# A change to a kernel

A Trainium2 kernel in Tile. Each change is traced through the code before it is run; then its result is given, and at the end why.

## The kernel

This version passes the check below. Parts that the changes do not touch are left out, as marked.

~~~python
from contextlib import ExitStack
import concourse.bass as bass
import concourse.tile as tile
from concourse import mybir
from concourse.bass import ts
from concourse.masks import make_causal_mask, make_identity
from concourse._compat import with_exitstack
F32 = mybir.dt.float32
BF16 = mybir.dt.bfloat16
AF = mybir.ActivationFunctionType
ALU = mybir.AluOpType
AX = mybir.AxisListType
# ... lines 13 to 36 left out
):
    nc = tc.nc
    B, T, D = x.shape
    HD = W1.shape[1]
    P = 128
    hd = D // H
    scale = float(hd) ** -0.5
    TB = 512
    NTT = TB // P
    NHALF = T // TB
    NC = D // P
# ... lines 48 to 50 left out
    NQ = HD // D
    HB = D // 2
    RING = 9
    const = ctx.enter_context(tc.tile_pool(name="const", bufs=1))
    wp = ctx.enter_context(tc.tile_pool(name="wp", bufs=RING))
    kvp = ctx.enter_context(tc.tile_pool(name="kvp", bufs=3))
    act = ctx.enter_context(tc.tile_pool(name="act", bufs=2))
    xrp = ctx.enter_context(tc.tile_pool(name="xrp", bufs=1))
    pp = ctx.enter_context(tc.tile_pool(name="pp", bufs=1))
    rowp = ctx.enter_context(tc.tile_pool(name="rowp", bufs=1))
    tmp = ctx.enter_context(tc.tile_pool(name="tmp", bufs=2))
    small = ctx.enter_context(tc.tile_pool(name="small", bufs=2))
    kept = ctx.enter_context(tc.tile_pool(name="kept", bufs=1, space=bass.MemoryType.DRAM))
    ps_st = ctx.enter_context(tc.tile_pool(name="ps_st", bufs=1, space=PSUM))
    ps_po = ctx.enter_context(tc.tile_pool(name="ps_po", bufs=1, space=PSUM))
    ps_l = ctx.enter_context(tc.tile_pool(name="ps_l", bufs=1, space=PSUM))
    ctx.enter_context(tc.manual_schedule())
    blocks = [(b, h) for b in range(B) for h in range(NHALF)]
    NB = len(blocks)
    now = {"PE": 0.0, "DVE": 0.0, "ACT": 0.0, "POOL": 0.0}
    written, left = {}, {}
    shape = [None]
    pool_spans = []
    NEVER = float("inf")
# ... lines 75 to 78 left out
    def due(reads=(), writes=()):
        t = 0.0
        for k in reads:
            t = max(t, written.get(k, 0.0))
        for k in writes:
            t = max(t, left.get(k, 0.0))
        return t
    def note(engine, ns, reads=(), writes=(), port=False):
        start = max(now[engine], due(reads, writes))
# ... lines 88 to 90 left out
        now[engine] = end
# ... lines 92 to 94 left out
        for k in reads:
            left[k] = max(left.get(k, 0.0), end + SYNC)
        for k in writes:
            written[k] = end + SYNC
        return end
    def note_pe(ns, form, reads=(), writes=()):
        now["PE"] = max(now["PE"], due(reads, writes))
        if shape[0] != form:
            shape[0] = form
            now["PE"] += SWITCH
        note("PE", ns, reads)
        spent[0] += ns
        for k in writes:
            written[k] = now["PE"] + PIPE
# ... lines 109 to 116 left out
    def sooner(reads, writes, dve, act):
        t = due(reads, writes)
        return "DVE" if max(now["DVE"], t) + dve <= max(now["ACT"], t) + act else "ACT"
    margin = [1500]
    def either(out, a, b, op, reads, writes):
# ... lines 122 to 126 left out
        if max(now["DVE"], t) + on_dve + margin[0] < max(now["POOL"], t) + on_pool:
# ... lines 128 to 135 left out
    def bank_at():
        free = [left.get(("l", i), 0.0) for i in range(3) if not live[i]]
        return min(free, default=NEVER)
    def lin_bank():
        i = min(
            (i for i in range(3) if not live[i]),
            key=lambda i: left.get(("l", i), 0.0),
# ... lines 143 to 145 left out
    def copy_out(dst, bank, src, writes=(), last=True):
        key = ("l", bank)
        if sooner([key], writes, 690, 585) == "DVE":
            nc.vector.tensor_copy(dst, src)
            note("DVE", 690, [key], writes)
        else:
            nc.scalar.copy(dst, src)
            note_act(585, None, [key], writes)
        live[bank] = not last
    def combine_out(out, bank, src, other, reads=(), writes=(), op=ALU.add, last=True):
        nc.vector.tensor_tensor(out, src, other, op)
        note("DVE", 690, [("l", bank), *reads], writes)
        live[bank] = not last
    def matmul(ps, lhsT, rhs, start, stop, reads=(), bank=None):
        for j in range(HPG):
            r = slice(j * hd, (j + 1) * hd)
            nc.tensor.matmul(
                ps[r, :], lhsT[:, r], rhs, start=start, stop=stop, skip_group_check=True
            )
        n = 1
        for d in rhs.shape[1:]:
            n *= d
        note_pe(2 * COLUMN * n, "columns", reads, [] if bank is None else [("l", bank)])
    MM = 853
    TR = 108
    def rows_of(w, i, k):
        r0 = (i * NC + k) * P
        return w[r0 : r0 + P, :]
    def quarter(w, i, kh, fh):
        r0, f0 = kh * HB, i * D + fh * HB
        if w is W2:
            r0, f0 = kh * (HD // 2) + i * HB, fh * HB
        return w[r0 : r0 + HB, f0 : f0 + HB].rearrange("(k p) n -> p k n", p=P)
    def mlp_steps(n):
        return [("u", n, i) for i in range(NQ)] + [("d", n, part) for part in range(4)]
    plan = {
        -1: [("mod", 1), ("turn",), ("mod", 0), ("sums", "k", 0), ("at", 0)]
        + [("load_xa", 1), ("sums", "q", 0), ("k", 0), ("norm_a", 1), ("q", 0), ("columns",)]
        + [("sums", "v", 0), ("at", 1), ("v", 0)],
# ... lines 185 to 217 stand in the diff
    def source_of(step):
        kind = step[0]
        if kind == "u":
            return W1, step[-1]
        if kind == "proj":
            return Wproj, 0
        return column_source[kind]
    ORDER = ("A11", "A12", "S2", "S1", "S3", "S4", "A22")
    DOWN_ORDER = (("A11", "S1"), ("S4", "A12"), ("S2",), ("S3", "A22"))
    AT = {"A11": (0, 0), "A12": (1, 0), "A22": (1, 1)}
    FULL = {"A11": (0, 0), "A12": (1, 0), "A21": (0, 1), "A22": (1, 1)}
    RAW = ((0, 0), (1, 0), (0, 1), (1, 1))
    GATES = {"a": (2, bproj), "m": (5, None)}
    def raw_step(step):
        return step[0] in ("k", "q", "v") and step[1] == 0
    def pieces_of(step):
        kind = step[0]
        if kind == "mod" and step[1] < 2:
            return []
        if kind == "mod":
            return [(Wada, step[1], kh, fh) for kh, fh in RAW]
        if kind == "gates":
            return [(Wada, GATES[step[1]][0], kh, fh) for kh, fh in RAW]
        if kind == "beside":
            return pieces_of(step[1])
        if kind == "proj" and step[1] not in plain_proj:
            return [(Wproj, 0, *AT[a]) if a in AT else (Wproj, 0, a) for a in ORDER]
        if kind == "proj":
            return [(Wproj, 0, k) for k in range(NC)]
        if kind == "d":
            return [
                (W2, i, *AT[a]) if a in AT else (W2, i, a)
                for a in DOWN_ORDER[step[2]]
                for i in range(NQ)
# ... lines 252 to 260 left out
    order = [at for w in range(-1, NB + 1) for step in plan[w] for at in pieces_of(step)]
    costs = {"at": 16 * TR, "mt": 16 * TR, "gates": 4 * MM, "mod": 4 * MM}
    costs["at"] = 0
    costs.update({kind: 14 * MM for kind in ("k", "q", "v", "u", "proj")})
    def planned_time(w):
        parts = sum(8 * MM * len(DOWN_ORDER[step[2]]) for step in plan[w] if step[0] == "d")
        return parts + sum(costs.get(step[0], 0) for step in plan[w])
    ring, used, taken = [], set(), [0]
    queue_free = [0.0]
    def fetch(upto=NEVER):
        while len(ring) < min(len(order), upto) and (len(ring) < RING or len(ring) - RING in used):
# ... lines 272 to 276 left out
            w = wp.tile([P, D], F32, tag="w", name=f"w_{i}")
            if len(at) == 4:
                nc.sync.dma_start(w.rearrange("p (k n) -> p k n", n=HB), quarter(*at))
            elif is_sum:
# ... lines 281 to 284 left out
            queue_free[0] = max(queue_free[0], now["PE"]) + 450
# ... lines 286 to 303 left out
    def row_tile(name):
        return tmp.tile([P, NTT, D], F32, tag="hat", name=name, bufs=1)
    def load_x(n):
        b, h = blocks[n]
# ... lines 308 to 321 left out
    for i in (1, 0):
        ada[i] = act.tile([P, NC, TB], F32, tag="hT", name=f"ada_{i}", bufs=NQ)
        for kh in range(2):
            nc.sync.dma_start(
                ada[i][:, 2 * kh : 2 * kh + 2, :],
                Wada[kh * HB : (kh + 1) * HB, i * D : (i + 1) * D].rearrange("(k p) n -> p k n", p=P),
            )
    cond_act = tmp.tile([P, TB], F32, tag="top", name="cond_act", bufs=1)[:B, :]
# ... lines 330 to 334 left out
    for some in row_sets:
        count = sum(n for _, n in some)
# ... lines 337 to 377 left out
    def modulation(i):
        at = [] if i in ada else take(4)
# ... lines 380 to 398 left out
        flat = small.tile([P, P], F32, tag="flat", name=f"flat_{i}", bufs=1)
# ... lines 400 to 407 left out
        if i in NORMS:
# ... lines 409 to 413 left out
            nc.vector.scalar_tensor_tensor(gain, grown, 1.0, spread(o_g), ALU.add, ALU.mult)
            nc.vector.scalar_tensor_tensor(shift, grown, 1.0, spread(o_b), ALU.add, ALU.mult)
            nc.vector.tensor_tensor(shift, shift, spread(O_BADA + shift_at * NC), ALU.add)
# ... lines 417 to 427 left out
    def gates(kind):
        i, bias = GATES[kind]
        at = take(4)
        part = {kf: halves(j) for kf, j in zip(RAW, at)}
        b_gate = tmp.tile([P, D], F32, tag="y", name=f"b_gate_{kind}")[:B, :]
        nc.sync.dma_start(b_gate, bada[i * D : (i + 1) * D].unsqueeze(0).to_broadcast([B, D]))
        if bias is not None:
            b_out = tmp.tile([P, D], F32, tag="y", name=f"b_out_{kind}")[:B, :]
            nc.sync.dma_start(b_out, bias.unsqueeze(0).to_broadcast([B, D]))
# ... lines 437 to 455 left out
        for name, row in made:
            kept_rows[name] = kept.tile([B, D], F32, tag=f"kept_{name}", name=f"kept_{name}")
            nc.sync.dma_start(kept_rows[name], row)
    def gate_broadcasts(b, kind):
        for name in [name for name in (f"g{kind}", f"gb{kind}") if name in kept_rows]:
            row = rowp.tile([P, D], F32, tag=f"row{name}", name=f"row_{name}_{b}")
            nc.sync.dma_start(row, kept_rows[name][b : b + 1, :].to_broadcast([P, D]))
# ... lines 463 to 465 left out
        at = sum(1 for other in jobs if other[2]) if first else len(jobs)
        jobs.insert(at, (job, reads, first))
    def run_jobs(everything=False):
        while jobs and (
            everything or (now["DVE"] <= now["PE"] and due(jobs[0][1]) <= now["PE"])
# ... lines 471 to 473 left out
    def run_transfers(everything=False):
        while transfers and (
            everything or max(queue_free[0], transfers[0][0]) <= now["PE"]
        ):
            ready, transfer = transfers.pop(0)
            queue_free[0] = max(queue_free[0], now["PE"], ready) + 700
            transfer()
    pool_jobs = []
    def run_pool_jobs(everything=False):
        while pool_jobs and (
            everything or (now["POOL"] <= now["PE"] and due(pool_jobs[0][1]) <= now["PE"])
# ... lines 485 to 493 left out
    def run_excursions(limit=None):
        n = len(excursions) if limit is None else min(limit, len(excursions))
        for _ in range(n):
            excursions.pop(0)[0]()
    def hurry():
        while jobs and due(jobs[0][1]) <= now["PE"] + 500:
            jobs.pop(0)[0]()
        while excursions and due(excursions[0][1]) <= now["PE"] + 500:
            excursions.pop(0)[0]()
    hats, last_rows = {}, []
    def normalize(tiles, key, sources):
        for t in range(NTT):
            written["hat", key, t] = NEVER
# ... lines 507 to 510 left out
        def statistics(t):
            st = small.tile([P, nc.vector.BN_STATS_DIM], F32, tag="st", name=f"st_{key}_{t}")
# ... lines 513 to 525 left out
        def apply():
            rows = row_tile(f"xh_{key}") if key[0] == "m" else None
            for t, xt in enumerate(tiles):
                xh = xt if rows is None else rows[:, t, :]
                if key == "a0" and t % 2:
                    nc.vector.tensor_scalar(
                        xh, xt, rstd[:, t : t + 1], offset[:, t : t + 1], ALU.mult, ALU.add
# ... lines 533 to 543 left out
    def normalize_tile(xt, key, t, source):
        mv = small.tile([P, 2], F32, tag="mv1", name=f"mv_{key}_{t}")
        rstd = small.tile([P, 1], F32, tag="rstd1", name=f"rstd_{key}_{t}")
        offset = small.tile([P, 1], F32, tag="offset1", name=f"offset_{key}_{t}")
        st = small.tile([P, nc.vector.BN_STATS_DIM], F32, tag="st", name=f"st_{key}_{t}")
# ... lines 549 to 555 left out
        written["hat", key, t] = NEVER
# ... lines 557 to 575 left out
    def turn_rows(key, tiles, xm):
        squares = xm.rearrange("p c (j r) -> p (c j) r", r=P)
        there = kept.tile([D, TB], F32, tag=f"turned_{int(key[1:]) % 2}", name=f"turned_{key}")
        def turn(t):
# ... lines 580 to 583 left out
            if t == NTT - 1:
                ready = now["DVE"] + SYNC
                for a in range(P // SQ):
                    transfers.append((ready, lambda a=a: put(a)))
                transfers.append((ready + 5000, get))
# ... lines 589 to 593 left out
        def get():
            nc.sync.dma_start(xm, there.rearrange("(c p) n -> p c n", p=P))
            written["spread", key] = queue_free[0] + 5000
        written["spread", key] = NEVER
        for t in range(NTT):
            add_job(lambda t=t: turn(t), [("hat", key, t)])
    def modulated(key, gain, shift, b, guards):
        for t in ("B11", "B21", "B22", "T1", "T2", "T3", "T4"):
            written[key, t] = NEVER
# ... lines 603 to 619 left out
        at = {t: (key, t) for t in part}
# ... lines 621 to 624 left out
        for c in range(NC):
# ... lines 626 to 629 left out
            elif turned is None:
# ... lines 631 to 641 left out
            writes = [at["B11"], at["T1"]] if c < 2 else [at["B21"], at["B22"]]
            cost = 500 if rows_turned else 770
            on_dve = sooner([held], writes, cost, 780) == "DVE" if turned is None else c % 2
            if on_dve:
                nc.vector.tensor_scalar(
                    xm[:, c, :], from_ps, gain[:, c, b : b + 1], shift[:, c, b : b + 1],
                    ALU.mult, ALU.add,
                )
                note("DVE", cost, [held], writes, port=rows_turned)
            else:
                nc.scalar.activation(
                    xm[:, c, :], from_ps, AF.Identity,
                    bias=shift[:, c, b : b + 1], scale=gain[:, c, b : b + 1],
                )
                note_act(780, None, [held], writes)
            if turned is None and not rows_turned:
                live[bank] = False
            if c == 1:
                nc.vector.tensor_tensor(part["T1"], part["T1"], part["B11"], ALU.subtract)
                note("DVE", 700, [at["B11"], at["T1"]], [at["T1"]], port=True)
        nc.vector.tensor_tensor(part["T2"], part["B22"], part["T1"], ALU.subtract)
        note("DVE", 700, [at["B22"], at["T1"]], [at["T2"]], port=True)
        for out, a, b in (("T3", "T2", "B11"), ("T4", "B21", "T2")):
            if turned is None:
                either(part[out], part[a], part[b], ALU.subtract, [at[a], at[b]], [at[out]])
            else:
                nc.vector.tensor_tensor(part[out], part[a], part[b], ALU.subtract)
                note("DVE", 700, [at[a], at[b]], [at[out]], port=True)
    def accumulate(pairs, reads=(), close=True):
        yield reads, [BANK]
        bank = lin_bank()
        for i, (lhsT, rhs) in enumerate(pairs):
            if i:
                yield [], []
            matmul(banks[bank], lhsT, rhs, i == 0, close and i == len(pairs) - 1, reads, bank)
        return bank
    qTs, kTs, vs = {}, {}, {}
    projected, valued = set(), set()
    xm_of, hTs, hidden = {}, {}, set()
    SUMS = (("S1", "A21", "A22", ALU.add), ("S2", "S1", "A11", ALU.subtract),
            ("S3", "A11", "A21", ALU.subtract), ("S4", "A12", "S2", ALU.subtract))
    LABEL = {id(Wqkv): "qkv", id(W1): "up", id(W2): "down", id(Wproj): "proj"}
    def keep(w, i, a, piece):
        at = kept.tile([P, D], F32, tag=f"kept_{LABEL[id(w)]}_{i}_{a}", name=f"kept_{LABEL[id(w)]}_{i}_{a}")
        kept_sums[id(w), i, a] = at
        nc.sync.dma_start(at, piece)
    def weight_sums(step, part):
        w, i = source_of(step)
        stage = act.tile([P, NC, TB], F32, tag="hT", name=f"sums_{step[0]}_{i}", bufs=NQ)
        got = {"A11": part[0, 0], "A12": part[1, 0], "A21": part[0, 1], "A22": part[1, 1]}
        for j, (out, a, b, op) in enumerate(SUMS):
            got[out] = stage[:, j, :].rearrange("p (k n) -> p k n", n=HB)
            nc.gpsimd.tensor_tensor(got[out], got[a], got[b], op)
            keys = [("sums", *step, x) for x in (a, b)]
            note("POOL", 1290, keys, [("sums", *step, out)])
            keep(w, i, out, stage[:, j, :])
        return got
    IN_PLACE = (("A22", "A21", "A22", ALU.add, "S1"), ("A21", "A11", "A21", ALU.subtract, "S3"),
                ("A11", "A22", "A11", ALU.subtract, "S2"), ("A12", "A12", "A11", ALU.subtract, "S4"))
    def preparation():
        todo = [(Wproj, 0)] + [(w, i) for w in (W1, W2) for i in range(NQ)]
        loaded = []
        def load(w, i):
            stage = act.tile([P, NC, TB], F32, tag="hT", name=f"prep_{LABEL[id(w)]}_{i}", bufs=NQ)
            got = {}
            for j, kf in enumerate(RAW):
                a = next(a for a in ("A11", "A12", "A21", "A22") if FULL[a] == kf)
                got[a] = stage[:, j, :]
                nc.sync.dma_start(got[a].rearrange("p (k n) -> p k n", n=HB), quarter(w, i, *kf))
            loaded.append((w, i, got, now["PE"] + 12000))
        load(*todo.pop(0))
        while loaded:
            if todo:
                load(*todo.pop(0))
            w, i, got, ready = loaded.pop(0)
            if (w is W2, i) == (True, 0):
                written["prepared up"] = 0.0
# ... lines 719 to 724 left out
    def run_preparation(everything=False):
        while prepared[0] is not None:
            if not everything and (
                now["PE"] < prepared[0][1] or min(now["POOL"], now["DVE"]) > now["PE"]
# ... lines 729 to 732 left out
            except StopIteration:
                prepared[0] = None
                written["prepared"] = 0.0
    summed = {}
    def sum_weights(step):
        at = take(4)
# ... lines 739 to 743 left out
    def strassen(step, x, dest, target, row, done, put=None, after={}):
        name = "_".join(map(str, step))
# ... lines 746 to 753 left out
        def product(a, t, bank=None):
            start = bank is None
            reads = [(x, t)] + ([("sums", *step, a)] if raw and a[0] == "S" else [])
            for i in range(2):
                for k in range(2):
                    if i + k:
                        yield [], []
                    elif start:
# ... lines 762 to 780 left out
        def place(f, t, bank, other=None, reads=(), last=True):
            if put is not None:
                put(f, t, bank, blocks_of(bank), other, reads, last)
            elif other is None:
# ... lines 785 to 787 left out
        def partial(kind):
            return tmp.tile([P, 2, HB], F32, tag=kind, name=f"{kind}_{name}", bufs=1)
        k1, k2, k4 = "p1", "u2", "u4"
        a = yield from product("A11", "B11")
        p1 = partial("p1")
        copy_out(p1, a, blocks_of(a), [k1], last=False)
        before = tail_key[0]
        early = written.get(before, 0.0) == NEVER
        if early:
            a = yield from product("A12", "B21", a)
            place(0, 0, a)
        b = yield from product("S2", "T2")
        if written.get(before, 0.0) == NEVER:
            yield [before], []
        u2 = partial("u2")
        combine_out(u2, b, blocks_of(b), p1, [k1], [k2])
        if not early:
            a = yield from product("A12", "B21", a)
            place(0, 0, a)
        c = yield from product("S1", "T1")
        u4 = partial("u4")
        combine_out(u4, c, blocks_of(c), u2, [k2], [k4], last=False)
        d = yield from product("S3", "T3")
        place(1, 1, d, u4, [k4], last=False)
        key = ("tail", *step)
        def tail():
            yield from product("S4", "B22", c)
            place(0, 1, c, u2, [k2])
            yield from product("A22", "T4", d)
            place(1, 0, d, u2, [k2])
            if raw:
                release(*at)
            written[key] = 0.0
            done()
# ... lines 822 to 830 stand in the diff
            f"a{n}",
            lambda f, t: dst[:, half(f, 2), half(t, HB)],
            (tag, n),
            False,
            done,
        )
    def project_v(step):
        n = step[1]
        yield [("free for v", n)], []
        def valued_now():
            valued.add(n)
            written["v done", n] = 0.0
        v = kvp.tile([P, NTT, D], F32, tag="v", name=f"v_{n}", bufs=2)
        vs[n] = v
        yield from strassen(
            step,
            f"a{n}",
            lambda f, t: v[:, half(t, 2), half(f, HB)],
            ("v", n),
            True,
            valued_now,
        )
    residual, stored = {}, {}
    y_count, y_keys = [0], {}
    def y_key(kind, new=False):
        if kind not in y_keys or new:
            y_keys[kind] = ("y", y_count[0] % 2)
            y_count[0] += 1
        return y_keys[kind]
    LANDING = 10000
    def add_to(xt, other, reads, writes, op=ALU.add):
        either(xt, xt, other, op, [*reads, *writes], writes)
    def half_sums(n, t):
        att = qTs[n]
# ... lines 865 to 867 left out
        if t == "T1":
# ... lines 869 to 873 left out
            for other in ("B11", "B21", "B22"):
                written[key, other] = 0.0
            for other in ("T2", "T3", "T4"):
                written[key, other] = NEVER
        part = xm_of[key]
        if t == "T2":
            part[t] = tmp.tile([P, 2, HB], F32, tag="t2", name=f"t2_{n}", bufs=1)
# ... lines 881 to 884 left out
    def project_half(n):
        yield [("attended", n)], []
        half_sums(n, "T2")
        for other in ("B11", "B21", "B22"):
            written[f"p{n}", other] = written["att", n]
        for t in range(NTT):
            xt_job = lambda t=t: add_to(
                residual[n][:, t, :], gate_rows["gba"], [("row", "gba")], [("xr", n, t)]
            )
            pool_jobs.append((xt_job, [("xr", n, t)]))
        def put(f, t, bank, ps, other, reads, last):
            c = half(f, HB)
            y = tmp.tile([P, 2, HB], F32, tag="y", name=f"y_{n}_{f}_{t}", bufs=2)
            ky = y_key("proj", True)
# ... lines 899 to 904 left out
            add_to(residual[n][:, half(t, 2), c], y, [ky], [("xr", n, 2 * t), ("xr", n, 2 * t + 1)])
        def done():
            run_pool_jobs(True)
            normalize([residual[n][:, t, :] for t in range(NTT)], f"m{n}", [("xr", n, t) for t in range(NTT)])
            written["normal", n] = 0.0
        after = {"B11": lambda: half_sums(n, "T3"), "B21": lambda: half_sums(n, "T4")}
        yield from strassen(("proj", n), f"p{n}", None, None, True, done, put, after)
    def project_out(n):
        at = take(NC)
# ... lines 914 to 916 left out
        for t, xt in enumerate(tiles):
            xt_job = lambda t=t, xt=xt: add_to(xt, gate_rows["gba"], [("row", "gba")], [("xr", n, t)])
            pool_jobs.append((xt_job, [("xr", n, t)]))
        last = n == NB - 1
        begun = []
        def begin(t):
            bank = yield from accumulate(
# ... lines 924 to 926 left out
        for t, xt in enumerate(tiles):
            if last:
                while len(begun) <= max(t, 1):
                    yield from begin(len(begun))
# ... lines 931 to 936 left out
            else:
                bank = yield from accumulate(
                    [(attT[:, c, ts(t, P)], piece(at[c])) for c in range(NC)], [("att", n)]
                )
            y = tmp.tile([P, D], F32, tag="y", name=f"y_{n}_{t}", bufs=2)
            ky = y_key("proj", True)
            combine_out(y, bank, banks[bank], gate_rows["ga"], [("row", "ga")], [ky], ALU.mult)
            if last:
                run_pool_jobs(True)
                nc.vector.tensor_tensor(xt, xt, y, ALU.add)
                note("DVE", 700, [ky, ("xr", n, t)], [("xr", n, t)], port=True)
                following = normalize_tile(xt, f"m{n}", t, ("xr", n, t))
# ... lines 949 to 951 left out
            else:
                add_to(xt, y, [ky], [("xr", n, t)])
# ... lines 954 to 957 left out
        if not last:
            normalize(tiles, f"m{n}", [("xr", n, t) for t in range(NTT)])
    def up(step):
        _, n, q = step
# ... lines 962 to 969 left out
        def finished():
            if q == NQ - 1:
                written["m used", n] = 0.0
# ... lines 973 to 975 left out
        written["g", n, q] = NEVER
        hT = act.tile([P, NC, TB], F32, tag="hT", name=f"hT_{n}_{q}", bufs=NQ)
        hTs[n, q] = hT
        yield from strassen(
# ... lines 980 to 987 left out
    def settle(n, f, t, y, ky):
        c = half(f, HB)
        gate = gate_rows["gm"][:, c].unsqueeze(1).to_broadcast([P, 2, HB])
        keys = [("xr", n, 2 * t), ("xr", n, 2 * t + 1)]
        add_to(y, gate, [("row", "gm")], [ky], ALU.mult)
        add_to(residual[n][:, half(t, 2), c], y, [ky], keys)
    def store(n, t):
        b, h = blocks[n]
# ... lines 996 to 998 left out
        stored[n + 1] = max(stored.get(n + 1, 0.0), due([("xr", n, 2 * t), ("xr", n, 2 * t + 1)]))
    def down(n, part):
        left_half, right_half = slice(0, HB), slice(HB, TB)
        at = iter(take(NQ * len(DOWN_ORDER[part])))
# ... lines 1003 to 1035 left out
        def last_product(u3, next_pieces):
# ... lines 1037 to 1039 left out
            xr = residual[n]
            b, h = blocks[n]
            for m in range(2):
                nc.vector.tensor_tensor(u3[:, m, :], u3[:, m, :], gate, ALU.mult)
                nc.vector.tensor_tensor(xr[:, m, c], xr[:, m, c], u3[:, m, :], ALU.add)
                note("DVE", 800, [key("u3")], [("xr", n, m)])
            for m in range(2):
# ... lines 1047 to 1060 left out
                nc.vector.tensor_tensor(xr[:, m, c], xr[:, m, c], y, ALU.add)
                note("DVE", 800, [("l", bank)], [("xr", n, m)])
                live[bank] = False
                r0 = h * TB + m * P
                nc.sync.dma_start(out[b, r0 : r0 + P, :], xr[:, m, :])
            release(*next_pieces)
        def stage(kind, tag, bufs=1):
            return tmp.tile([P, 2, HB], F32, tag=tag, name=f"{kind}_d_{n}", bufs=bufs)
        def key(kind):
            return {"u1": "p1", "u3": "p1", "u5": "u4", "u2": "u2"}.get(kind) or y_key(kind)
        got = partials
        if part == 0:
            yield [("g", n, 0), ("g", n, 1), "prepared"], []
            combine(nc.vector, "B12", "B12", "B11")
            bank, ps = yield from product("B11")
# ... lines 1076 to 1078 left out
            bank, ps = yield from product("B12")
            got["u5"] = stage("p5", "u4")
            copy_out(got["u5"], bank, ps, [key("u5")])
        elif part == 1:
            bank, ps = yield from product("B22")
# ... lines 1084 to 1088 left out
            bank, ps = yield from product("B21")
# ... lines 1090 to 1094 left out
        elif part == 2:
            bank, ps = yield from product("B22")
# ... lines 1097 to 1100 left out
            settle(n, 0, 1, v3, key("v3"))
            add_to(u2, b2_rows[:, 1:, :].to_broadcast([P, 2, HB]), [], [key("u2")])
        else:
            u2, u5 = got["u2"], got["u5"]
            bank, ps = yield from product("B11")
            u3 = stage("u3", "p1")
            combine_out(u3, bank, ps, u2, [key("u2")], [key("u3")])
            add_to(u5, u3, [key("u3")], [key("u5")])
            settle(n, 1, 1, u5, key("u5"))
            store(n, 1)
            if n == NB - 1:
                yield from last_product(u3, next_pieces=[next(at) for _ in range(NQ)])
                return
            bank, ps = yield from product("B21")
            y = stage("y21", "y", 2)
            y_key("y21", True)
            combine_out(y, bank, ps, u3, [key("u3")], [key("y21")])
            settle(n, 1, 0, y, key("y21"))
            store(n, 0)
            for q in range(NQ):
                hTs.pop((n, q))
    def perform(step):
        kind = step[0]
        if kind == "mod":
            yield from modulation(step[1])
        elif kind == "columns":
            parameter_columns()
        elif kind == "turn":
            yield from turn_first()
        elif kind == "gates":
            yield from gates(step[1])
        elif kind == "load_xa":
            x_pre[step[1]] = load_x(step[1])
            written["x", f"a{step[1]}"] = now["PE"] + 6000
# ... lines 1135 to 1149 stand in the diff
            normalize(x_pre.pop(step[1]), key, [("x", key)] * NTT)
        elif kind == "at":
            n = step[1]
            guards = [("m used", n - 3)] if n > 2 else [("v done", 0)] if n == 2 else []
            start(modulated(f"a{n}", *columns_of["a"], blocks[n][0], guards))
        elif kind == "beside":
            start(perform(step[1]))
        elif kind == "sums":
            sum_weights(step[1:])
        elif kind == "mt":
            n = step[1]
            guards = [("v done", n + 1)]
            start(modulated(f"m{n}", *columns_of["m"], blocks[n][0], guards))
        elif kind == "k":
            yield [("free for k", step[1])], []
            yield from project_T(step, kTs, kvp, "kT", lambda: None)
        elif kind == "q":
            yield from project_T(step, qTs, act, "qT", lambda: projected.add(step[1]))
        elif kind == "v":
            yield from project_v(step)
        elif kind == "preps":
            prepared[0] = [preparation(), 0.0]
            written["prepared up"] = written["prepared"] = NEVER
        elif kind == "rows":
            gate_broadcasts(*step[1:])
        elif kind == "proj":
            n = step[1]
            written["hat", f"m{n}", 0] = NEVER
            yield from (project_out if n in plain_proj else project_half)(n)
        elif kind == "u":
            yield from up(step)
        elif kind == "d":
            yield from down(*step[1:])
    def linear(windows):
        for w in windows:
            for step in plan[w]:
                yield from perform(step)
    main, sides = [None, None], []
    stream = {"due": 0.0, "rate": 0.0}
    def advance(thread):
        try:
            thread[1] = next(thread[0])
        except StopIteration:
            thread[0] = None
            if thread is not main:
                sides.remove(thread)
    def start(it):
        thread = [it, None]
        sides.append(thread)
        advance(thread)
    def wait_of(need):
        reads, writes = need
        t = due(reads, [k for k in writes if k is not BANK])
        if BANK in writes:
            t = max(t, bank_at())
        return max(0.0, t - now["PE"])
    def threads():
        return sides + ([main] if main[0] is not None else [])
    def linear_wait():
        return min((wait_of(thread[1]) for thread in threads()), default=NEVER)
    def work():
        if linear_wait() == NEVER:
# ... lines 1212 to 1214 left out
        if linear_wait() == NEVER:
            run_preparation(True)
        assert linear_wait() < NEVER
        before = spent[0]
# ... lines 1219 to 1233 left out
    def until(condition):
        while not condition():
            work()
    def step_aside(reads, writes):
        while threads():
            if linear_wait() == NEVER:
                hurry()
            own, other = wait_of((reads, writes)), linear_wait()
            if done_linear[0] < stream["due"]:
                if other > own + 100:
                    break
            elif own <= max(other, 50):
                break
            work()
        while BANK in writes and bank_at() == NEVER:
# ... lines 1249 to 1254 left out
    groups = [(n, g) for n in range(NB) for g in range(NC)]
    def score_units(n, g):
        h = blocks[n][1]
# ... lines 1258 to 1270 left out
    def weight_units(n, g):
        h = blocks[n][1]
# ... lines 1273 to 1284 left out
    units = [u for ng in groups for u in score_units(*ng)]
# ... lines 1286 to 1289 left out
    unit_at = [0]
# ... lines 1291 to 1293 left out
    def keys_of(n, kh):
        return kTs[n - blocks[n][1] + kh]
# ... lines 1296 to 1300 left out
    def scores(n, g, parts):
        h = blocks[n][1]
        for gg in {part[4]: None for part in parts}:
            if (n, gg) not in maxima:
                maxima[n, gg] = small.tile([P, 2, NTT, HPG], F32, tag="mx", name=f"mx_{n}_{gg}")
        reads = [("qT", n), ("kT", n - h + parts[0][1])]
# ... lines 1307 to 1314 left out
        if units[unit_at[0] + 1 :] == [] or units[unit_at[0] + 1][:2] != (n, g):
            split_maxima(n, g, h)
    def scores_by_heads(n, g, parts, reads):
        h = blocks[n][1]
        for some in (range(HPG - 1), range(HPG - 1, HPG)):
# ... lines 1320 to 1333 left out
            for j, bank in of.items():
                if parts[0][1] == h:
# ... lines 1336 to 1340 left out
                    nc.vector.tensor_tensor(place, place, shape_of, ALU.add)
# ... lines 1342 to 1348 left out
    def scores_at_once(n, g, parts, reads):
        h = blocks[n][1]
        step_aside(reads, ["st"])
        sc = ps_st.tile([P, HPG, TB], F32, tag="st", name=f"sc_{n}_{g}_{parts[0][0]}_{parts[0][1]}")
# ... lines 1353 to 1364 left out
        if parts[0][1] == h:
# ... lines 1366 to 1369 left out
            nc.vector.tensor_tensor(place, place, shape_of.to_broadcast(place.shape), ALU.add)
# ... lines 1371 to 1376 left out
    def split_maxima(n, g, h):
# ... lines 1378 to 1381 left out
        rest = small.tile([P, NTT, HPG], F32, tag="rest", name=f"rest_{n}_{g}")
# ... lines 1383 to 1386 left out
        on_pool = max(now["POOL"], ready) + 1000 < max(now["DVE"], ready) + 2200
# ... lines 1388 to 1392 left out
        for _ in range(4):
# ... lines 1394 to 1398 left out
    def maxima_rows():
        while rows_due:
# ... lines 1401 to 1411 left out
            row = tmp.tile([P, TB], BF16, tag="mrow", name=f"mrow_{n}_{g}")
# ... lines 1413 to 1419 left out
    def weights_T(n, g, parts):
        h = blocks[n][1]
        qT = qTs[n]
        reads = [("qT", n), ("kT", n)] + [("mrow", n, gg) for gg in {part[3] for part in parts}]
        step_aside(reads, ["st"])
        st = ps_st.tile([P, HPG, TB], F32, tag="st", name=f"st_{n}_{g}_{parts[0][0]}")
# ... lines 1426 to 1437 left out
        for k, c0, w, gg in parts:
            kT = keys_of(n, k // NTT)
            for j in range(HPG):
                r = slice(j * hd, (j + 1) * hd)
                nc.tensor.matmul(
                    st[:, j, c0 : c0 + w],
                    kT[r, gg, ts(k % NTT, P)],
# ... lines 1445 to 1451 left out
        pT = pp.tile([P, HPG, TB], F32, tag=f"p{slot}", name=f"pT_{n}_{g}_{parts[0][0]}")
# ... lines 1453 to 1456 left out
        if parts[0][0] >= h * NTT:
            for _, c0, _, _ in parts:
# ... lines 1459 to 1470 left out
    def weigh(n, g, parts, pT, slot, last):
        h = blocks[n][1]
        reads = [("p", slot), ("v", n - h + parts[-1][0] // NTT)]
        step_aside(reads, ["po"] if parts[0][0] == 0 else [])
        if parts[0][0] == 0:
            outs[n, g] = ps_po.tile([P, TB], F32, tag="o", name=f"po_{n}_{g}")
        po = outs[n, g]
        for k, c0, w, _ in parts:
# ... lines 1479 to 1490 left out
    def finish(n, g):
# ... lines 1492 to 1494 left out
        step_aside([("acc", n, g), *(("p", slot) for *_, slot in more)], [BANK])
        bank = lin_bank()
        terms = [(0, TB, acc, slot)] + [(c0, w, pT, slot) for parts, pT, slot in more for _, c0, w, _ in parts]
# ... lines 1498 to 1505 left out
        free_p.extend([slot, *(held for *_, held in more)])
        top = tmp.tile([P, TB], F32, tag="top", name=f"top_{n}_{g}", bufs=1)
        rec = tmp.tile([P, TB], F32, tag="rec", name=f"rec_{n}_{g}", bufs=1)
# ... lines 1509 to 1526 left out
        if (n, g) == first_end:
# ... lines 1528 to 1530 left out
            written["attended", n] = 0.0
# ... lines 1532 to 1535 left out
        if n == NB - 1 and g == NC - 2:
# ... lines 1537 to 1540 left out
        if g == NC - 1:
            written["attended", n] = 0.0
    shared = {}
    def add_weights(n, g, parts, pT, slot):
        if (n, g) == first_end:
            unadded.append((parts, pT, slot))
            return
        acc, first = totals[n, g]
        for _, c0, w, _ in parts:
            for j in range(HPG):
                into = acc[:, j, TB - w :]
                keys = [("p", slot)], [("acc", n, g), ("p", first)]
                if j % 2 and (n, g) == groups[-1]:
                    nc.vector.tensor_tensor(into, into, pT[:, j, c0 : c0 + w], ALU.add)
                    note("DVE", 150 + 2 * w, *keys, port=True)
                else:
                    nc.gpsimd.tensor_tensor(into, into, pT[:, j, c0 : c0 + w], ALU.add)
                    note("POOL", 230 + 2.07 * w, *keys)
    def attend():
        previous = None
        for n in range(NB):
            h = blocks[n][1]
            slots = []
            mine = sum(exp_need(parts) for g in range(NC) for parts in weight_units(n, g))
            for g in range(NC):
                nxt = groups.index((n, g)) + 1
                n_slots = len(weight_units(n, g))
                over = n_slots - 1 if g % 2 == 0 else n_slots
                for k in range(n_slots):
                    upto = len(units)
                    if nxt < len(groups):
                        lo, m = first_unit[groups[nxt]], len(score_units(*groups[nxt]))
                        upto = lo + min(m, -(-(k + 2) * m // over))
                        if (n, g) == (0, NC - 1) and k < n_slots - 1:
                            upto = lo + k
                        if k == n_slots - 1 and nxt + 1 < len(groups):
                            upto += max(1, len(score_units(*groups[nxt + 1])) // n_slots)
                    slots.append((g, k, n_slots, upto))
            mine += sum(score_need(*unit) for unit in units[unit_at[0] : slots[-1][3]])
# ... lines 1580 to 1585 stand in the diff
                parts = weight_units(n, g)[k]
                while rows_due and any((n, part[3]) not in m_rows for part in parts):
                    maxima_rows()
                pT, slot = weights_T(n, g, parts)
                run_excursions(1)
                pace(exp_need(parts))
                maxima_rows()
                if previous is not None:
                    close(*previous)
                for i in (n, n + 1) if h == 0 else (n,):
                    written["free for v", i] = 0.0
                if k > 0:
                    add_weights(n, g, [part for part in parts if part[3] == g], pT, slot)
                previous = (n, g, parts, pT, slot, k == n_slots - 1)
                if (n, g, k) == (0, NC - 1, n_slots - 1):
                    next_scores()
                    close(*previous)
                    previous = None
                while unit_at[0] < upto:
                    ns = score_need(*units[unit_at[0]])
                    next_scores()
                    if h == 0:
                        run_excursions(1)
                    pace(ns)
                if previous is None:
                    maxima_rows()
        return previous
    def close(n, g, parts, pT, slot, last):
        until(lambda: n - blocks[n][1] + parts[-1][0] // NTT in valued)
        own, other = [[part for part in parts if (part[3] == g) == of] for of in (True, False)]
        weigh(n, g, own, pT, slot, last)
        if other:
            shared[n, g + 1] = other, pT, slot
        elif parts[0][0] > 0 and (n, g) != first_end:
            free_p.append(slot)
        if parts[0][0] == 0:
            totals[n, g] = (pT, slot)
            if (n, g) in shared:
                more, pT, slot = shared.pop((n, g))
                weigh(n, g, more, pT, slot, False)
                add_weights(n, g, more, pT, slot)
                if (n, g) != first_end:
                    free_p.append(slot)
        if last:
            finish(n, g)
    def next_scores():
        until(lambda: units[unit_at[0]][0] in projected)
        scores(*units[unit_at[0]])
        unit_at[0] += 1
    def pace(ns):
        stream["due"] += ns * stream["rate"]
    def exp_need(parts):
        used = parts[-1][1] + parts[-1][2]
        return 600 + 900 * used / TB
    def score_need(n, g, parts):
        ns = 300 + sum(100 + 2100 * w / TB for _, _, _, w, _ in parts)
        return ns + (150 + 550 * len(parts) if parts[0][1] == blocks[n][1] else 0)
# ... lines 1643 to 1648 stand in the diff
        if n > 1:
            written["free for v", n] = NEVER
        if n > 2:
            written["free for k", n] = NEVER
    for t in range(NTT):
        written["att", NB - 1, t] = NEVER
    ident_b = const.tile([P, P], BF16, tag="ident_b", name="ident_b")
    nc.vector.tensor_copy(ident_b, ident)
    normalize(x_pre.pop(0), "a0", [("x", "a0")] * NTT)
    run_jobs(True)
    open_main([-1], 1.0)
    b2_rows = const.tile([P, 2, HB], F32, tag="b2_rows", name="b2_rows")
    nc.scalar.dma_start(b2_rows.rearrange("p a n -> p (a n)"), b2.unsqueeze(0).to_broadcast([P, D]))
    nc.gpsimd.tensor_tensor(b2_rows[:, 1, :], b2_rows[:, 1, :], b2_rows[:, 0, :], ALU.subtract)
    until(lambda: 0 in projected)
    for _ in range(len(TRIANGLE)):
        next_scores()
    maxima_rows()
    next_scores()
    until(lambda: main[0] is None)
    alone[0] = False
    open_main(range(NB + 1), 1.0)
    open_unit = attend()
    alone[0] = True
    margin[0] = 0
    run_excursions()
    run_jobs(True)
    written["attended", NB - 1] = 0.0
    close(*open_unit)
    run_jobs(True)
    drain()
_INS = [
    "x",
    "cond_1024",
# ... lines 1683 to 1697 left out
def kernel(**inputs):
# ... lines 1699 to 1701 left out
    from concourse import mybir as _mybir
    from concourse.bass_utils import run_bass_kernel_spmd as _run
# ... lines 1704 to 1721 left out
~~~

## The check

Each version is built for the chip and then run in the instruction-level simulator with its race detector on. The run must end, and the outputs must be finite and agree with the reference within bounds. A version can fail by a data race, a semaphore race, a deadlock, NaN or inf, wrong values, a read of memory that it has not written, or a refusal by the build. The simulator fills memory that was never written with NaN and refuses most reads of bytes that still belong to an earlier tile. Tile gives a tile its slot at its first write; tiles of one tag take their slots in the order in which the code first writes them, while other ready work may be reordered; a deadlock over slots is found when the kernel is built.

## Change 1, to the kernel above

~~~diff
--- before.py
+++ after.py
@@ -185,33 +185,36 @@
         0: [("load_xa", 2), ("preps",), ("k", 1), ("norm_a", 2), ("gates", "a"), ("q", 1)]
         + [("mod", 4), ("at", 2), ("v", 1), ("mod", 3), ("gates", "m")],
     }
-    late = []
+    late, downs = [], []
     for w in range(1, NB):
         n = w - 1
         m = mlp_steps(n)
         even = blocks[n][1] == 0
         rows_a = [("rows", blocks[n][0], "a")] if even else []
         rows_m = [("rows", blocks[n][0], "m")] if even else []
-        own = m[:1] + ([("load_xa", w + 2)] if w + 2 < NB else []) + m[1:3]
-        own += [("norm_a", w + 2)] if w + 2 < NB else []
+        at = [("at", w + 2)] if w + 2 < NB else []
+        ups = m[:1] + ([("load_xa", w + 2)] if w + 2 < NB else []) + m[1:3]
+        ups += ([("norm_a", w + 2)] if w + 2 < NB else []) + m[3:4] + at
+        head = rows_a + [("load_xr", n)]
+        if w == 1:
+            steps = head + [("k", w + 1), ("proj", n), ("mt", n), ("q", w + 1)]
+        elif w == 2:
+            steps = downs[2:] + [("v", w)] + head + [("proj", n), ("mt", n), ("q", w + 1), ("k", w + 1)]
+        elif w < NB - 1:
+            steps = late + head + [("v", w), ("proj", n), ("mt", n)] + downs + [("q", w + 1), ("k", w + 1)]
+        else:
+            steps = late + head + [("v", w), ("proj", n), ("mt", n)] + downs
+        cut = m[2] if blocks[w][1] == 0 else None
+        i = ups.index(cut) if cut in ups else len(ups)
+        plan[w] = steps + rows_m + ups[:i]
+        late, downs = ups[i:], m[4:]
+        if w == 1:
+            plan[w] += downs[:2]
         if w == NB - 1:
-            steps = late[:1] + [("load_xr", n)] + rows_a + [("proj", n), ("mt", n)] + late[1:]
-            steps += [("v", w)] + rows_m + own + m[3:6]
-            late = m[6:]
-        else:
-            steps = late + [("v", w), ("load_xr", n)] + rows_a + [("proj", n), ("k", w + 1)]
-            if w == 1:
-                steps = [("load_xr", n)] + rows_a + [("k", w + 1), ("proj", n)]
-            steps += [("mt", n), ("q", w + 1)] + rows_m + own
-            at = [("at", w + 2)] if w + 2 < NB else []
-            if blocks[w][1] == 0:
-                late = m[3:4] + at + m[4:]
-            else:
-                steps += m[3:4] + at + m[4:6]
-                late = m[6:]
-        plan[w] = steps
+            plan[w] += late + downs[:2]
+            downs = downs[2:]
     n = NB - 1
-    plan[NB] = [("load_xr", n), late[0], ("beside", ("proj", n)), late[1], ("mt", n)] + mlp_steps(n)
+    plan[NB] = [("load_xr", n), downs[0], ("beside", ("proj", n)), downs[1], ("mt", n)] + mlp_steps(n)
     plain_proj = (NB - 2, NB - 1)
     kept_sums = {}
     column_source = {"k": (Wqkv, 1), "q": (Wqkv, 0), "v": (Wqkv, 2)}
@@ -822,9 +825,14 @@
         written[key] = NEVER
         tail_key[0] = key
         start(tail())
+    def key_tag(n):
+        return "odd_kT" if n % 2 else f"even_kT_{n // 2 % 2}"
     def project_T(step, store, pool, tag, done):
         n = step[1]
-        dst = pool.tile([P, NC, TB], F32, tag=tag, name=f"{tag}_{n}")
+        if tag == "kT":
+            dst = pool.tile([P, NC, TB], F32, tag=key_tag(n), name=f"{tag}_{n}", bufs=1)
+        else:
+            dst = pool.tile([P, NC, TB], F32, tag=tag, name=f"{tag}_{n}")
         store[n] = dst
         yield from strassen(
             step,
@@ -1135,15 +1143,17 @@
         elif kind == "load_xr":
             n = step[1]
             b, h = blocks[n]
-            if n == NB - 2:
-                xr = kvp.tile([P, NTT, D], F32, tag="kT", name=f"xr_{n}")
+            if n % 2:
+                yield [("free for xr", n)], []
+                spare = key_tag(min(n + 3, NB))
+                xr = kvp.tile([P, NTT, D], F32, tag=spare, name=f"xr_{n}", bufs=1)
             else:
                 xr = xrp.tile([P, NTT, D], F32, tag="xr", name=f"xr_{n}")
             residual[n] = xr
             for t in range(NTT):
                 r0 = h * TB + t * P
                 nc.sync.dma_start(xr[:, t, :], x[b, r0 : r0 + P, :])
-                landed = max(now["PE"], stored.get(n, 0.0)) + LANDING + 700 * t
+                landed = max(now["PE"], stored.get(n - 1, 0.0)) + LANDING + 700 * t
                 written["xr", n, t] = landed
         elif kind == "norm_a":
             key = f"a{step[1]}"
@@ -1580,6 +1590,7 @@
             stream["rate"] = planned_time(n) / mine * (0.7 if n == 0 else 1.0)
             written["free for k", n + 2 if n % 2 else n + 1] = 0.0
             written["free for k", n + 1] = 0.0
+            written["free for xr", n - 1] = 0.0
             for g, k, n_slots, upto in slots:
                 if (n, g) == groups[-1]:
                     margin[0] = -2000
@@ -1643,6 +1654,7 @@
     needs = sum(exp_need(parts) for n in range(NB) for g in range(NC) for parts in weight_units(n, g))
     needs += sum(score_need(*unit) for unit in units)
     for n in range(NB):
+        written["free for xr", n] = 0.0 if n == NB - 1 else NEVER
         written["attended", n] = NEVER
         written["v done", n] = NEVER
         written["m used", n] = NEVER
~~~

### Trace

1. Hunks in order.
- Plan: `downs` of block n move to `plan[n+2]`, after `proj` and `mt`. From w=2 on, `("q", w+1)` precedes `("k", w+1)`. `load_xr` and `rows_a` move ahead of `v`.
- `key_tag`, `project_T`: tag `kT` (3 slots) becomes `odd_kT`, `even_kT_0`, `even_kT_1`, one slot each.
- `load_xr`: odd n waits on `"free for xr"` and borrows an even key tag. `landed` uses `stored.get(n - 1)`.
- `attend`: sets `"free for xr", n - 1` at the start of block n.
- Initialisation of `"free for xr"`.

2. Sizes. `m[3:4]` is the last up step, so NQ=4. The four chunks of `xm` give D=512. B is not printed; NB=8 with two halves is used as a sample. The key tiles take 3 × 8 KiB before and after, and `xr` `[P,4,512]` is also 8 KiB. Space is unchanged.

3. Plans by hand.
- plan[1]: xr0, k2, proj0, mt0, q2, u0–u3, at3, d0 parts 0,1.
- plan[2]: d0 parts 2,3, v2, xr1, proj1, mt1, q3, k3, u0, load_xa4, u1.
- plan[3]: u2, norm_a4, u3, at4, rows_a, xr2, v3, proj2, mt2, d1×4, q4, k4, rows_m, four ups, at5.
- plan[4]: here `late` is empty, since odd w sets `i = len(ups)`. xr3, v4, proj3, mt3, d2×4, q5, k5, u0, load_xa6, u1.
- plan[7]: late ups of 5, xr6, v7, proj6, mt6, d5×4, rows_m, ups, d6 parts 0,1.
- plan[8]: xr7, d6 part 2, proj7, d6 part 3, and so on.
Every up and down step appears exactly once.

4. Do the one-slot tags hand over in order?
- `even_kT_0`: k0, xr1 (`key_tag(4)`), k4, xr5, xr7 (`key_tag(min(10,8))`).
- `even_kT_1`: k2, xr3, k6.
- `odd_kT`: k1, k3, k5, k7.
xr1 waits until `attend` reaches n=2, when all `weights_T` reads of k0 by block 1 are traced. k4 follows d1×4, which hold `store(1, 1)` and `store(1, 0)`. k3's own guard is freed at n=1, while k1 is in use, but k3 stands behind the `yield [("free for xr", n)], []` of xr1 in the same thread. k5 stands behind xr3 likewise. xr7 follows d5×4 of plan[7]. The body of `store` is left out. On the printed lines each successor comes after the last user.

5. Tag `xr` in `xrp` now holds even blocks only. xr0 is stored at the head of plan[2] and xr2 is loaded in plan[3]. xr2 is stored in plan[4] and xr4 is loaded in plan[5]. No overlap arises.

6. `hT`, 4 slots. The ups of block n follow the downs of n−1 in plan[n+1], and the downs of n follow all four ups, including the `late` ones. Closed by the step order.

7. Gate rows, `rowp` bufs=1. `rows_m` of block 2 is placed by `steps + rows_m`, after d1×4. The downs of blocks 2 and 3 both run before the next `rows_m` in plan[5], which follows d3×4. `rows_a` precedes `proj` of its block, and `proj` of the previous block lies a whole plan earlier. Each `settle` sees its own batch's gate.

8. Tags `p1`, `u2`, `u4`. Block 0's split downs stay adjacent: plan[1] ends with parts 0,1 and plan[2] opens with parts 2,3. No `strassen` step cuts between them. Part 0 now follows the tail of `proj`; it writes `u4`, which `proj` read in `place(1, 1, d, u4, ...)` before its tail. No printed line of `down` waits for that tail.

9. `qT`, 2 slots. q3 takes the slot of q1, which the tail of proj1 may still read. Only `mt1`, a side thread, stands between them in plan[2]. A cycle can arise if q3's `S2` product is traced before the tail's matmuls. The choice is made in `work`, which is left out, so this stays a possibility.

10. `stored.get(n - 1, 0.0)` feeds only the time estimate `landed`. It moves no data.

11. What orders the scores after the key projection? `next_scores` waits only on `until(lambda: units[unit_at[0]][0] in projected)`, and `projected.add` is the `done` of q. The k step passes `lambda: None`. Before the change k came first, and q's `strassen` held at `yield [before], []` until k's tail had finished, so `projected` implied complete keys. With q first that implication is gone. When q's tail ends, k has issued at most `A11`, `A12` and `S2`, because it holds at the same yield. Only block (0,0) of `kT` is written by then.

12. Does another printed line hold the read? `reads` contains `("kT", n - h + parts[0][1])`, but `due` uses `written.get(k, 0.0)`. No printed line sets that key to NEVER; `up` sets `written["g", n, q] = NEVER` itself, and v has `valued`. The opening lines of `strassen` are left out. On the printed lines only pacing separates the read from the writes.

13. Pacing for odd w, with w=3, in units of MM. Late ups 28, v 14, proj 14, mt 2, downs 56, q 14, k 14, ups 56: total 198, and k ends at 142, or 72%, about 74% with its tail. Block 4's first score unit comes at the last slot of g=2, through `upto += max(1, ...)`. Most of block 3's `mine` is spent by then, roughly 80%. k4 is probably complete, with a thin margin.

14. Pacing for even w, with w=4. v 14, proj 14, mt 2, downs 56, q 14, k 14, ups 28: total 142. q ends at 100 (70%), and its tail ends a few products into k, near 104 (73%). k's tail ends a few products into u0, near 118 (83%). Block 4 has h=0, so its own groups are cheap and block 5's first group, with two key halves, is a large part of `mine`. From `score_need` and `exp_need` that group starts near 52% of the stream, so `until` stalls on q5 and lets go at 73%. The linear stream is then ahead of `stream["due"]`, and `step_aside` breaks at `own <= max(other, 50)`. Units with kh=0 read k4, which is complete. They raise `due` to about 70%. Units with kh=1 read `keys_of(5, 1)`, which is k5, at or before that point. The order of units is left out; an order by query tile brings the read earlier still.

15. What the read meets. k5's blocks (0,1) and (1,0) are written only in `tail()`. A score matmul traced before those writes is not ordered after them by Tile, and the bytes in `odd_kT` still belong to k3. The simulator refuses such a read. For w=2 the total is about 110 with k3's tail ending near 78%, so the same fault is borderline there.

16. Weighing. Slot handovers, gates and `hT` close on printed lines. The cycle of step 9 is possible only. The lost ordering of steps 11 to 15 has no printed line that closes it, and the estimate for even w puts the read of `kT` ahead of its last writes, though by a few percent and with the unit order unseen. The forecast is a read of key bytes that the new tile has not yet written.

Verdict before the run: it reads memory that it has not written, or goes out of bounds (chance of passing: 36 in 100).

### Result

The version read memory that it had not written, or went out of bounds.

~~~text
RuntimeError: Attempt to read data for sbuf tensor kT_4_8140 (id: 639) accessed memory that's potentially conflicting with
  - xr_1_4862 (line 1149, id: 394)
~~~

## Trying a fix

Step 11 found it: `projected` no longer implies complete keys. The message's `kT_4`, read before its writes, conflicts with `xr_1`, the earlier tile in `even_kT_0`. Steps 13 and 14 expected k5 instead. The score wait must include the k step's `done`; this keeps the new plan.

~~~diff
--- before.py
+++ after.py
@@ -680,5 +680,5 @@
         return bank
     qTs, kTs, vs = {}, {}, {}
-    projected, valued = set(), set()
+    projected, valued, keyed = set(), set(), set()
     xm_of, hTs, hidden = {}, {}, set()
     SUMS = (("S1", "A21", "A22", ALU.add), ("S2", "S1", "A11", ALU.subtract),
@@ -1173,5 +1173,5 @@
         elif kind == "k":
             yield [("free for k", step[1])], []
-            yield from project_T(step, kTs, kvp, "kT", lambda: None)
+            yield from project_T(step, kTs, kvp, "kT", lambda: keyed.add(step[1]))
         elif kind == "q":
             yield from project_T(step, qTs, act, "qT", lambda: projected.add(step[1]))
@@ -1641,5 +1641,5 @@
             finish(n, g)
     def next_scores():
-        until(lambda: units[unit_at[0]][0] in projected)
+        until(lambda: units[unit_at[0]][0] in projected and units[unit_at[0]][0] in keyed)
         scores(*units[unit_at[0]])
         unit_at[0] += 1
~~~

The tail of `strassen` calls `done()` after its last `place`, so scores are traced only after all four key blocks. `free for k` and `free for xr` for the needed steps are released when the preceding block starts, so the wait should end. No space is added. The longer stall shifts the interleaving, and the possible `qT` cycle of step 9 or a left-out guard could still fail; that is the lesser risk. Chance of passing: 70 in 100.

The patched version passed the check.

The pass bears out the missing wait: `keyed` fills after the last key `place`. This cures the fault but orders slightly more than needed, since in odd blocks the units with kh=0 read only the earlier key tile; that overlap is given up. The plan stays. "must include" is too strong: any hold that keeps the score read back until the k step's last `place` would do. The patched version was not run on a chip.

## Why change 1 failed

The rule comes from the code and the message: a read traced before the writes of its tile is not held for them. Before the change k came first, and the hold `yield [before], []` in the next `strassen` (at w=1 that of `proj`) made `projected` imply complete keys.

On a chip (not run) the matmul would take values of the earlier tile as keys. Whether wrong maxima spoil the output depends on left-out lines.

The trace in hindsight. Right cause, wrong pair. Step 11 decided it, with step 12.

- Step 13, "k4 is probably complete": false. The sums 198 and 142 hold, but "roughly 80%" was a guess on left-out `score_units` and `weight_units`, and `if other > own + 100: break` lets scores pass the pace.
- Step 15, "the bytes in `odd_kT` still belong to k3", and the estimate for even w in step 16: the reported slot is `even_kT_0`, filled by a step of `plan[3]`. No run shows a fault on k5.

Step 14 rested on the same left-out lines. Step 1 is too broad: block 0's `downs` are split over `plan[1]` and `plan[2]`, ahead of `proj` of block 1, those of block NB-2 are split over `plan[NB-1]` and `plan[NB]`, those of block NB-1 stay in `plan[NB]`, and at w=2 `load_xr` comes after `v`; step 3 has the order of these steps right. Step 12's doubt is settled: nothing left out holds the read. Step 9's cycle did not arise; the patched version keeps that plan.

To carry over. When a plan swaps two producer steps, list each consumer's `until` condition and check that it, or another hold, still implies that every tile the consumer reads is complete. A flag that covered the other step only through their old order no longer protects it, and time estimates do not replace it.
